# Attention stage: DMA issue moved to the sync engine, head-0 loads over two queues, the low-part subtraction shared per step; conv group loop unrolled

A Trainium2 kernel in raw Bass, reviewed for correctness before it was run.

## The reference

~~~python
import numpy as np
import jax
import jax.numpy as jnp
def _softmax(x, axis=-1):
    return jax.nn.softmax(x, axis=axis)
def _gelu(x):
    return jax.nn.gelu(x, approximate=True)
def _silu(x):
    return jax.nn.silu(x)
def _sigmoid(x):
    return jax.nn.sigmoid(x)
def _layernorm(x, axis=-1, eps=1e-5):
    m = jnp.mean(x, axis=axis, keepdims=True)
    v = jnp.var(x, axis=axis, keepdims=True)
    return (x - m) / jnp.sqrt(v + eps)
def _scatter_add(tgt, idx, src, axis=0):
    return tgt.at[idx].add(src)
def _segment_sum(src, seg, n):
    return jax.ops.segment_sum(src, seg, n)
kernel_name = 'mk_conv_seq_d2_conv_nchw384_ce5685'
def setup_inputs(seed: int = 0):
    np.random.seed(seed)
    _w = jnp.asarray
    def _rec_inputs():
        import jax
        import jax.numpy as jnp
        _gk = jax.random.key(seed)
        x = -0.0005058 + 1 * jax.random.normal(jax.random.fold_in(_gk, 1), (4, 384, 48, 48), jnp.float32)
        return x
    x = _rec_inputs()
    def _L0_conv_setup():
        import jax, jax.numpy as jnp
        import numpy as np
        from jax import lax
        DIM = 384
        NUM_HEADS = 8
        HEAD_DIM = DIM // NUM_HEADS
        KS = 7
        LN_EPS = 1e-06
        BN_EPS = 1e-05
        def _layernorm(t, g, b):
            mu = jnp.mean(t, axis=-1, keepdims=True)
            var = jnp.mean(jnp.square(t - mu), axis=-1, keepdims=True)
            return (t - mu) * lax.rsqrt(var + LN_EPS) * g + b
        key = jax.random.key(seed)
        ks = jax.random.split(key, 8)
        B, C, H, W = (4, DIM, 48, 48)
        x = jax.random.normal(ks[0], (B, C, H, W), dtype=jnp.float32)
        conv_w = jax.random.normal(ks[1], (C, 1, KS, KS), dtype=jnp.float32) * (1.0 / KS)
        bn_gamma = jnp.ones((C,), jnp.float32)
        bn_beta = jnp.zeros((C,), jnp.float32)
        bn_mean = jnp.zeros((C,), jnp.float32)
        bn_var = jnp.ones((C,), jnp.float32)
        ln_gamma = jnp.ones((C,), jnp.float32)
        ln_beta = jnp.zeros((C,), jnp.float32)
        qkv_w = jax.random.normal(ks[2], (3 * C, C), dtype=jnp.float32) * C ** (-0.5)
        qkv_b = jnp.zeros((3 * C,), jnp.float32)
        proj_w = jax.random.normal(ks[3], (C, C), dtype=jnp.float32) * C ** (-0.5)
        proj_b = jnp.zeros((C,), jnp.float32)
        return dict(x=x, conv_w=conv_w, bn_gamma=bn_gamma, bn_beta=bn_beta, bn_mean=bn_mean, bn_var=bn_var, ln_gamma=ln_gamma, ln_beta=ln_beta, qkv_w=qkv_w, qkv_b=qkv_b, proj_w=proj_w, proj_b=proj_b)
    _L0_conv_all = _L0_conv_setup()
    _L0_conv_in = {k: v for k, v in _L0_conv_all.items() if k in ('conv_w', 'bn_gamma', 'bn_beta', 'bn_mean', 'bn_var', 'ln_gamma', 'ln_beta', 'qkv_w', 'qkv_b', 'proj_w', 'proj_b', )}
    del _L0_conv_all
    def _L1_conv_setup():
        import jax, jax.numpy as jnp
        import numpy as np
        C = 384
        H = 4 * C
        EPS_LN = 1e-06
        EPS_GRN = 1e-06
        key = jax.random.key(seed)
        ks = jax.random.split(key, 8)
        x = jax.random.normal(ks[0], (32, C, 28, 28), dtype=jnp.float32)
        dw_w = jax.random.normal(ks[1], (C, 1, 7, 7), dtype=jnp.float32) * 0.02
        dw_b = jnp.zeros((C,), dtype=jnp.float32)
        ln_g = jnp.ones((C,), dtype=jnp.float32)
        ln_b = jnp.zeros((C,), dtype=jnp.float32)
        w1 = jax.random.normal(ks[2], (C, H), dtype=jnp.float32) * 0.02
        b1 = jnp.zeros((H,), dtype=jnp.float32)
        grn_g = jnp.zeros((H,), dtype=jnp.float32)
        grn_b = jnp.zeros((H,), dtype=jnp.float32)
        w2 = jax.random.normal(ks[3], (H, C), dtype=jnp.float32) * 0.02
        b2 = jnp.zeros((C,), dtype=jnp.float32)
        return {'x': x, 'dw_w': dw_w, 'dw_b': dw_b, 'ln_g': ln_g, 'ln_b': ln_b, 'w1': w1, 'b1': b1, 'grn_g': grn_g, 'grn_b': grn_b, 'w2': w2, 'b2': b2}
    _L1_conv_all = _L1_conv_setup()
    _L1_conv_in = {k: v for k, v in _L1_conv_all.items() if k in ('dw_w', 'dw_b', 'ln_g', 'ln_b', 'w1', 'b1', 'grn_g', 'grn_b', 'w2', 'b2', )}
    del _L1_conv_all
    return {
        "x": x,
        "L0_conv_conv_w": _L0_conv_in["conv_w"],
        "L0_conv_bn_gamma": _L0_conv_in["bn_gamma"],
        "L0_conv_bn_beta": _L0_conv_in["bn_beta"],
        "L0_conv_bn_mean": _L0_conv_in["bn_mean"],
        "L0_conv_bn_var": _L0_conv_in["bn_var"],
        "L0_conv_ln_gamma": _L0_conv_in["ln_gamma"],
        "L0_conv_ln_beta": _L0_conv_in["ln_beta"],
        "L0_conv_qkv_w": _L0_conv_in["qkv_w"],
        "L0_conv_qkv_b": _L0_conv_in["qkv_b"],
        "L0_conv_proj_w": _L0_conv_in["proj_w"],
        "L0_conv_proj_b": _L0_conv_in["proj_b"],
        "L1_conv_dw_w": _L1_conv_in["dw_w"],
        "L1_conv_dw_b": _L1_conv_in["dw_b"],
        "L1_conv_ln_g": _L1_conv_in["ln_g"],
        "L1_conv_ln_b": _L1_conv_in["ln_b"],
        "L1_conv_w1": _L1_conv_in["w1"],
        "L1_conv_b1": _L1_conv_in["b1"],
        "L1_conv_grn_g": _L1_conv_in["grn_g"],
        "L1_conv_grn_b": _L1_conv_in["grn_b"],
        "L1_conv_w2": _L1_conv_in["w2"],
        "L1_conv_b2": _L1_conv_in["b2"],
    }
def reference(x, L0_conv_conv_w, L0_conv_bn_gamma, L0_conv_bn_beta, L0_conv_bn_mean, L0_conv_bn_var, L0_conv_ln_gamma, L0_conv_ln_beta, L0_conv_qkv_w, L0_conv_qkv_b, L0_conv_proj_w, L0_conv_proj_b, L1_conv_dw_w, L1_conv_dw_b, L1_conv_ln_g, L1_conv_ln_b, L1_conv_w1, L1_conv_b1, L1_conv_grn_g, L1_conv_grn_b, L1_conv_w2, L1_conv_b2):
    import jax
    import jax.numpy as jnp
    def _L0_conv_ref(x, conv_w, bn_gamma, bn_beta, bn_mean, bn_var, ln_gamma, ln_beta, qkv_w, qkv_b, proj_w, proj_b):
        import jax, jax.numpy as jnp
        import numpy as np
        from jax import lax
        DIM = 384
        NUM_HEADS = 8
        HEAD_DIM = DIM // NUM_HEADS
        KS = 7
        LN_EPS = 1e-06
        BN_EPS = 1e-05
        def _layernorm(t, g, b):
            mu = jnp.mean(t, axis=-1, keepdims=True)
            var = jnp.mean(jnp.square(t - mu), axis=-1, keepdims=True)
            return (t - mu) * lax.rsqrt(var + LN_EPS) * g + b
        B, C, H, W = x.shape
        N = H * W
        nh, hd = (NUM_HEADS, HEAD_DIM)
        scale = hd ** (-0.5)
        x_flat = x.reshape(B, C, N).transpose(0, 2, 1)
        local = lax.conv_general_dilated(x, conv_w, window_strides=(1, 1), padding='SAME', dimension_numbers=('NCHW', 'OIHW', 'NCHW'), feature_group_count=C)
        inv = bn_gamma * lax.rsqrt(bn_var + BN_EPS)
        local = local * inv[None, :, None, None] + (bn_beta - bn_mean * inv)[None, :, None, None]
        local_flat = local.reshape(B, C, N).transpose(0, 2, 1)
        x_norm = _layernorm(x_flat, ln_gamma, ln_beta)
        qkv = x_norm @ qkv_w.T + qkv_b
        qkv = qkv.reshape(B, N, 3, nh, hd).transpose(2, 0, 3, 1, 4)
        q, k, v = (qkv[0], qkv[1], qkv[2])
        local_q = _layernorm(local_flat, ln_gamma, ln_beta).reshape(B, N, nh, hd).transpose(0, 2, 1, 3)
        q = q + local_q
        attn = jax.nn.softmax(jnp.einsum('bhnd,bhmd->bhnm', q, k) * scale, axis=-1)
        out = jnp.einsum('bhnm,bhmd->bhnd', attn, v)
        out = out.transpose(0, 2, 1, 3).reshape(B, N, C)
        out = out @ proj_w.T + proj_b
        out = x_flat + out
        return out.transpose(0, 2, 1).reshape(B, C, H, W)
    def _L1_conv_ref(x, dw_w, dw_b, ln_g, ln_b, w1, b1, grn_g, grn_b, w2, b2):
        import jax, jax.numpy as jnp
        import numpy as np
        C = 384
        H = 4 * C
        EPS_LN = 1e-06
        EPS_GRN = 1e-06
        residual = x
        y = jax.lax.conv_general_dilated(x, dw_w, window_strides=(1, 1), padding=[(3, 3), (3, 3)], dimension_numbers=('NCHW', 'OIHW', 'NCHW'), feature_group_count=C)
        y = y + dw_b[None, :, None, None]
        y = jnp.transpose(y, (0, 2, 3, 1))
        mu = jnp.mean(y, axis=-1, keepdims=True)
        var = jnp.mean(jnp.square(y - mu), axis=-1, keepdims=True)
        y = (y - mu) * jax.lax.rsqrt(var + EPS_LN) * ln_g + ln_b
        y = jnp.einsum('bhwc,cf->bhwf', y, w1) + b1
        y = jax.nn.gelu(y, approximate=False)
        gx = jnp.sqrt(jnp.sum(jnp.square(y), axis=(1, 2), keepdims=True))
        nx = gx / (jnp.mean(gx, axis=-1, keepdims=True) + EPS_GRN)
        y = grn_g * (y * nx) + grn_b + y
        y = jnp.einsum('bhwf,fc->bhwc', y, w2) + b2
        y = jnp.transpose(y, (0, 3, 1, 2))
        return residual + y
    def _gn(v, G=32, eps=1e-5):
        B_, C_, H_, W_ = v.shape
        g = v.reshape(B_, G, C_ // G, H_, W_)
        m = jnp.mean(g, axis=(2, 3, 4), keepdims=True)
        s = jnp.var(g, axis=(2, 3, 4), keepdims=True)
        return ((g - m) / jnp.sqrt(s + eps)).reshape(v.shape)
    def _ln_c(v, eps=1e-6):
        m = jnp.mean(v, axis=1, keepdims=True)
        s = jnp.var(v, axis=1, keepdims=True)
        return (v - m) / jnp.sqrt(s + eps)
    def _ln_t(v, eps=1e-5):
        m = jnp.mean(v, axis=-1, keepdims=True)
        s = jnp.var(v, axis=-1, keepdims=True)
        return (v - m) / jnp.sqrt(s + eps)
    def _to_tokens(v):
        B_, C_, H_, W_ = v.shape
        return v.reshape(B_, C_, H_ * W_).transpose(0, 2, 1)
    def _from_tokens(t, like):
        B_, C_, H_, W_ = like.shape
        return t.transpose(0, 2, 1).reshape(B_, C_, H_, W_)
    x = _L0_conv_ref(x, L0_conv_conv_w, L0_conv_bn_gamma, L0_conv_bn_beta, L0_conv_bn_mean, L0_conv_bn_var, L0_conv_ln_gamma, L0_conv_ln_beta, L0_conv_qkv_w, L0_conv_qkv_b, L0_conv_proj_w, L0_conv_proj_b)
    x = _L1_conv_ref(x, L1_conv_dw_w, L1_conv_dw_b, L1_conv_ln_g, L1_conv_ln_b, L1_conv_w1, L1_conv_b1, L1_conv_grn_g, L1_conv_grn_b, L1_conv_w2, L1_conv_b2)
    return x
_drawn_inputs = setup_inputs
def setup_inputs(seed=0):
    import zlib
    import numpy as np
    out = dict(_drawn_inputs(seed))
    spreads = {'L0_conv_bn_gamma': (1.0, 0.6),
     'L0_conv_bn_beta': (0.0, 0.8),
     'L0_conv_bn_mean': (0.0, 0.8),
     'L0_conv_bn_var': (1.0, 0.6),
     'L0_conv_ln_gamma': (1.0, 0.2),
     'L0_conv_ln_beta': (0.0, 0.1),
     'L0_conv_qkv_b': (0.0, 0.1),
     'L0_conv_proj_b': (0.0, 0.1),
     'L1_conv_dw_b': (0.0, 0.1),
     'L1_conv_ln_g': (1.0, 0.2),
     'L1_conv_ln_b': (0.0, 0.463),
     'L1_conv_b1': (0.0, 0.1),
     'L1_conv_grn_g': (0.0, 0.282),
     'L1_conv_grn_b': (0.0, 0.1),
     'L1_conv_b2': (0.0, 0.1)}
    factors = {}
    for name, (base, spread) in spreads.items():
        noise = np.random.default_rng([zlib.crc32(name.encode()), seed]).standard_normal(out[name].shape)
        drawn = base * np.exp(spread * noise) if base else spread * noise
        out[name] = jnp.asarray(drawn.astype(out[name].dtype))
    for name, factor in factors.items():
        out[name] = (out[name] * factor).astype(out[name].dtype)
    return out
~~~

## The kernel before

This version passed the check below.

Parts that the change does not touch are left out, as marked.

~~~python
from contextlib import ExitStack
from itertools import product
import numpy as np
import concourse.bass as bass
from concourse import mybir
from concourse.alu_op_type import AluOpType as ALU
F32 = mybir.dt.float32
F32R = mybir.dt.float32r
ACT = mybir.ActivationFunctionType
AX = mybir.AxisListType
B, C, H, W = 4, 384, 48, 48
N = H * W
P = 128
CT = C // P
HEADS, HD = 8, 48
CHUNK = 384
NCH = N // CHUNK
FH = 4 * C
FT = FH // P
PR, PW = 8, 4
PS = PR * PW
PC = P // PS
PG = C // PC
RB, WB = H // PR, W // PW
RUN = RB * WB
TALL = (RB + 1) * WB
TAPS = 6 * PS
KS = 7
LATE = KS // 2
HALF_S = PS // 2
HALF_N = HALF_S * RUN
EARLY_S = LATE * PW
# ... lines 33 to 38 left out
def shared_consts(nc, ctx):
    ident = ctx.enter_context(nc.sbuf_tensor("ident", [P, P], F32))
    ones = ctx.enter_context(nc.sbuf_tensor("ones", [P, P], F32))
    made = ctx.enter_context(nc.semaphore("consts_made"))
    with nc.Block() as block:
        @block.gpsimd
        def _(pool):
            pool.memset(ident[:], 0.0).then_inc(made, 1)
            pool.memset(ones[:], 1.0).then_inc(made, 1)
            pool.wait_ge(made, 2)
            pool.affine_select(out=ident[:], in_=ident[:], compare_op=ALU.not_equal, fill=1.0, base=0,
                               pattern=[[-1, P]], channel_multiplier=1).then_inc(made, 1)
    return ident, ones
def half_pieces(n):
    return ((HALF_S, PS, WB),) if n % 2 else ((0, EARLY_S, 0), (EARLY_S, HALF_S, WB))
def at_least(eng, sem, count):
    if not isinstance(count, int) or count > 0:
        eng.wait_ge(sem, count)
def conv_stage(nc, tag, src, taps, affine, dst, nb=B):
    TURN = 18
    FULL_TURNS = (PG - 3) // TURN
    REST = 3 + FULL_TURNS * TURN
    with ExitStack() as ctx:
        def sb(name, shape, dt=F32):
            return ctx.enter_context(nc.sbuf_tensor(f"{tag}_{name}", shape, dt))
        def psum(name, shape):
            return ctx.enter_context(nc.psum_tensor(f"{tag}_{name}", shape, F32))
        def sem(name):
            return ctx.enter_context(nc.semaphore(f"{tag}_{name}"))
        band_raw = sb("band_raw", [P, 3, 6, PC, PS])
        band_hi = sb("band_hi", [P, 3, 6, PC, PS], F32R)
        band_lo = sb("band_lo", [P, 3, 6, PC, PS], F32R)
        x_raw = sb("x_raw", [P, 3, nb, RB, WB])
        x_hi = sb("x_hi", [P, 3, WB + 2, RB + 2, nb], F32R)
# ... lines 73 to 81 left out
        stored = [sem(f"stored{k}") for k in range(3)]
        par_in, zeroed, bn_sd, bn_dve = sem("par_in"), sem("zeroed"), sem("bn_sd"), sem("bn_dve")
        raw_zeroed = sem("raw_zeroed")
        x_hi_made, x_lo_made = sem("x_hi_made"), sem("x_lo_made")
        band_hi_made, band_lo_made = sem("band_hi_made"), sem("band_lo_made")
        conv_done, res_made = sem("conv_done"), sem("res_made")
        src_v = (src.rearrange("(g c) s b n -> g (c s) b n", c=PC) if len(src.shape) == 4 else
                 src.rearrange("b (g c) (s n) -> g (c s) b n", c=PC, s=PS))
        dst_v = dst.rearrange("(g c) s b n -> g (c s) (b n)", c=PC)
        batch_norm = affine.shape[1] == 4
        steps_bn = 4 if batch_norm else 2
        def groups(eng, body):
            for g in range(3):
                body(g, g)
            with eng.Fori(0, FULL_TURNS) as i:
                for k in range(TURN):
                    body(i * TURN + 3 + k, k % 3)
            for g in range(REST, PG):
                body(g, g % 3)
        def inner(t, k):
            return t[:, k, 1:WB + 1, 1:RB + 1, :]
        def within(g):
            return not isinstance(g, int) or g < PG
        def uses(g, k):
            return (g - k) // 3
        block = ctx.enter_context(nc.Block())
        @block.sync
        def _(sp):
            def load(g):
                k, use = g % 3, g // 3
                at_least(sp, x_lo_made, g - 2)
                sp.dma_start(x_raw[:, k].rearrange("p b r w -> p b (r w)"), src_v[g]).then_inc(x_in[k], 16)
                at_least(sp, band_lo_made, g - 2)
                if g < 3:
                    sp.wait_ge(raw_zeroed, g + 1)
# ... lines 117 to 125 left out
            for k in range(3):
                sp.wait_ge(stored[k], PG // 3 * 16)
        @block.scalar
        def _(act):
# ... lines 130 to 133 left out
            def finish(g, k):
                act.wait_ge(conv_done, g + 1)
                at_least(act, stored[k], uses(g, k) * 16)
                act.activation(res[:, k].rearrange("p b r w -> p w r b"), acc[:, k, 0:nb * (RB + 1) * WB].rearrange(
                    "p (w r b) -> p w r b", r=RB + 1, b=nb), ACT.Identity,
                               scale=scale[:, bass.ds(g, 1)], bias=shift[:, bass.ds(g, 1)]).then_inc(res_made, 1)
            def store(g, k):
                act.wait_ge(res_made, g + 1)
                act.dma_start(dst_v[g], res[:, k].rearrange("p b r w -> p (b r w)")).then_inc(stored[k], 16)
            def body(g, k):
                if within(g + 1):
# ... lines 145 to 163 left out
        def _(dve):
            def band(g, k):
                dve.wait_ge(band_hi_made, g + 1)
                at_least(dve, conv_done, g - 2)
                dve.tensor_tensor(band_lo[:, k], band_raw[:, k], f32(band_hi[:, k]), ALU.subtract).then_inc(band_lo_made, 1)
            def body(g, k):
                at_least(dve, conv_done, g - 2)
                dve.wait_ge(x_hi_made, g + 1)
                dve.tensor_tensor(inner(x_lo, k), x_raw[:, k].rearrange("p b r w -> p w r b"), f32(inner(x_hi, k)),
                                  ALU.subtract).then_inc(x_lo_made, 1)
                if within(g + 1):
                    band(g + 1, (k + 1) % 3)
# ... lines 176 to 179 left out
            if batch_norm:
# ... lines 181 to 186 left out
                dve.wait_ge(bn_dve, 3)
                dve.tensor_tensor(shift[:], par[:, 1], tmp[:, 2], ALU.subtract).then_inc(bn_dve, 1)
            else:
                dve.memset(scale[:], 1.0).then_inc(bn_dve, 1)
# ... lines 191 to 194 left out
        @block.gpsimd
        def _(pool):
            for k in range(3):
                pool.memset(band_raw[:, k], 0.0).then_inc(raw_zeroed, 1)
                pool.wait_ge(raw_zeroed, k + 1)
        @block.tensor
        def _(pe):
# ... lines 202 to 216 left out
def qkv_stage(nc, ident, x, local, ln_g, ln_b, wv_in, wqk_in, qb, kb, q_outs, k_outs, v_out, nb=B):
    S = nb * NCH
    NT = CHUNK // P
    OUTS = NT + 2 * CT
    with ExitStack() as ctx:
        def sb(name, shape, dt=F32):
            return ctx.enter_context(nc.sbuf_tensor(f"n_{name}", shape, dt))
        def psum(name, shape):
            return ctx.enter_context(nc.psum_tensor(f"n_{name}", shape, F32))
        def sem(name):
            return ctx.enter_context(nc.semaphore(f"n_{name}"))
# ... lines 228 to 266 left out
        L_PARTS = (PIECES_0 * CT * 16, PIECES_1 * CT * 16)
        block = ctx.enter_context(nc.Block())
        def flat(t):
            return t[:].rearrange("p t n -> p (t n)")
        def chunks(eng, body):
            for it in range(NCH):
                body(it, it)
# ... lines 274 to 282 left out
        def _(sp):
            def cols(t, s):
                return t[s // NCH, :, :, (s % NCH) * CHUNK:(s % NCH + 1) * CHUNK]
            def local_half(n):
                k = n % 2
                at_least(sp, to_tok, (n - 1) * 6 * NT)
                for first, last, at in half_pieces(n):
                    for t in range(CT):
                        sp.dma_start(lc[:, k, t, (first - k * HALF_S) * RUN:(last - k * HALF_S) * RUN].rearrange(
                            "p (s n) -> p s n", n=RUN), local[t * P:(t + 1) * P, first:last, n // 2, at:at + RUN]).then_inc(l_in[k], 16)
            sp.dma_start(xc[:, 0], cols(xs, 0)).then_inc(x_in, 16)
            local_half(0)
            sp.dma_start(gam[:], ln_g.rearrange("(t p) -> p t", p=P), allow_slow_non_contiguous=True).then_inc(par_in, 16)
            sp.dma_start(bet[:], ln_b.rearrange("(t p) -> p t", p=P), allow_slow_non_contiguous=True).then_inc(par_in, 16)
            for i, src in ((0, qb), (1, kb)):
                sp.dma_start(qk_bias[:, i], src.rearrange("(t p) -> p t", p=P), allow_slow_non_contiguous=True).then_inc(par_in, 16)
            sp.dma_start(wv_raw[:], wv_in).then_inc(par_in, 16)
            sp.dma_start(wqk_raw[:], wqk_in).then_inc(par_in, 16)
            for it in range(S + 3):
# ... lines 302 to 307 left out
                if it >= 3:
                    s = it - 3
                    at_least(sp, v_stored, s * 16)
                    sp.wait_ge(out_taken, s * OUTS + NT)
                    sp.dma_start(v_v[s // NCH, s % NCH], v[:, s % 2].rearrange("p t h two d -> p t (h two d)")).then_inc(v_stored, 16)
                    at_least(sp, k_stored, s * 32)
                    sp.wait_ge(out_taken, s * OUTS + NT + CT)
# ... lines 315 to 324 left out
        def _(dve):
# ... lines 326 to 341 left out
            def normal(which, j, t):
                dve.tensor_scalar(nrm[:, which, j % 2, t], ps_tok[:, t, 0:C], mv[:, t, 0:1], rstd[:, t:t + 1],
                                  ALU.subtract, ALU.mult).then_inc(normed, 1)
            def v_low(s, j, t):
                if t == 0:
                    at_least(dve, v_stored, (s - 1) * 16)
                dve.wait_ge(v_hi_made, s * NT + t + 1)
                dve.tensor_tensor(f32r(v[:, j % 2, t, :, 1, :]), slot(j, t).rearrange("p (h d) -> p h d", d=HD),
                                  v[:, j % 2, t, :, 0, :], ALU.subtract).then_inc(out_taken, 1)
            def k_low(s, j, t):
                if t == 0:
# ... lines 353 to 464 left out
        @block.gpsimd
        def _(pool):
            def body(it, j):
                s, n = it - 2, it - 1
                k, m = j % 2, (j + 1) % 2
                if earlier(it, 1):
                    at_least(pool, out_done, (n - 1) * OUTS)
                    for t in range(CT):
                        pool.wait_ge(hi_made, n * CT + t + 1)
                        pool.tensor_tensor(lo[:, m, t], full[:, m, t], f32(hi[:, m, t]), ALU.subtract).then_inc(lo_made, 1)
                if earlier(it, 2):
                    at_least(pool, q_stored, (s - 1) * 32)
                    for t in range(CT):
                        pool.wait_ge(q_hi_made, s * CT + t + 1)
                        pool.tensor_tensor(q_lo[:, k, t], q_full[:, k, t], f32(q_hi[:, k, t]), ALU.subtract).then_inc(q_lo_made, 1)
            chunks(pool, body)
        @block.tensor
        def _(pe):
            def tokens(u, src, first):
                at_least(pe, normed, u * NT)
                for t in range(NT):
# ... lines 486 to 513 left out
            def body(it, j):
# ... lines 515 to 527 left out
                if now(it):
                    half = j // 3
                    pe.wait_ge(l_in[half], (it // NCH + 1) * L_PARTS[half])
                    tokens(it * 2 + 1, lc[:, half], j % 3 * CHUNK)
                if earlier(it, 2):
# ... lines 533 to 539 left out
def norm_stage(nc, ident, src, ln_g, ln_b, dst, nb=B):
    S = nb * NCH
    NT = CHUNK // P
    with ExitStack() as ctx:
        def sb(name, shape, dt=F32):
            return ctx.enter_context(nc.sbuf_tensor(f"l_{name}", shape, dt))
        def psum(name, shape):
            return ctx.enter_context(nc.psum_tensor(f"l_{name}", shape, F32))
        def sem(name):
            return ctx.enter_context(nc.semaphore(f"l_{name}"))
# ... lines 550 to 564 left out
        RAW_PARTS = (PIECES_0 * CT * 16, PIECES_1 * CT * 16)
        dst_v = dst.rearrange("b (t p) n -> b p t n", p=P)
        block = ctx.enter_context(nc.Block())
        def chunks(eng, body):
            for it in range(NCH):
                body(it, it)
# ... lines 571 to 578 left out
        def _(sp):
            def half(n):
                k = n % 2
                at_least(sp, to_tok, (n - 1) * 3 * NT)
                for first, last, at in half_pieces(n):
                    for t in range(CT):
                        sp.dma_start(raw[:, k, t, (first - k * HALF_S) * RUN:(last - k * HALF_S) * RUN].rearrange(
                            "p (s n) -> p s n", n=RUN), src[t * P:(t + 1) * P, first:last, n // 2, at:at + RUN]).then_inc(raw_in[k], 16)
            half(0)
            for part, v in ((gam, ln_g), (bet, ln_b)):
                sp.dma_start(part[:], v.rearrange("(t p) -> p t", p=P), allow_slow_non_contiguous=True).then_inc(par_in, 16)
            half(1)
            for s in range(S):
# ... lines 592 to 594 left out
                sp.wait_ge(full_made, (s + 1) * CT)
                sp.dma_start(dst_v[s // NCH, :, :, (s % NCH) * CHUNK:(s % NCH + 1) * CHUNK], full[:, s % 2]).then_inc(stored, 16)
            sp.wait_ge(stored, S * 16)
        @block.vector
        def _(dve):
            dve.memset(eps[:], 1e-6).then_inc(eps_made, 1)
            def body(it, j):
                if now(it):
# ... lines 603 to 614 left out
                    for t in range(NT):
                        dve.tensor_scalar(nrm[:, k, t], ps_tok[:, k, t, 0:C], mv[:, t, 0:1], rstd[:, t:t + 1],
                                          ALU.subtract, ALU.mult).then_inc(normed, 1)
            chunks(dve, body)
        @block.scalar
# ... lines 620 to 635 left out
        def _(pe):
            def body(it, j):
                if now(it):
                    half, k = j // 3, j % 2
                    pe.wait_ge(raw_in[half], (it // NCH + 1) * RAW_PARTS[half])
                    at_least(pe, normed, (it - 1) * NT)
                    for t in range(NT):
# ... lines 643 to 655 left out
def attend_stage(nc, ident, q_in, k_in, v_in, out, nb=B):
    NHEAD = nb * HEADS
    KT = N // P
    PAIRS = KT // 2
    STEPS = NCH * PAIRS
    LAG = 4
    SLOTS = 6
    QT = N // P
    HQ = QT // 2
    UNITS = QT * (NCH // 2)
    assert UNITS == STEPS and (2 * STEPS) % SLOTS == 0
    ROW = 2 * HD
    KB = 64
    MROW = KB + HD
    MAX_FROM = 12
    FOLD_0_AT = MAX_FROM + UNITS // 2 + 1
    FOLD_1_AT = MAX_FROM + 1
    TURN_LAG = 4
    MADE = 7
    TURN = 10
    AHEAD = STEPS - MAX_FROM
    assert (NHEAD - 2) % TURN == 0 and TURN % 2 == 0
    HALF = STEPS // 2
    COMB_AT = {PAIRS * c + PAIRS - 1 + LAG + 2: c for c in range(NCH)}
    LO_DVE = [n for n in range(STEPS) if n % 2 == 1]
    ON_DVE = {n: i for i, n in enumerate(LO_DVE)}
    ON_POOL = {n: i for i, n in enumerate(n for n in range(STEPS) if n not in ON_DVE)}
    with ExitStack() as ctx:
        def sb(name, shape, dt=F32):
            return ctx.enter_context(nc.sbuf_tensor(f"a_{name}", shape, dt))
        def psum(name, shape):
            return ctx.enter_context(nc.psum_tensor(f"a_{name}", shape, F32))
        def sem(name):
            return ctx.enter_context(nc.semaphore(f"a_{name}"))
        q = sb("q", [P, 2, N], F32R)
        k_hi = sb("k_hi", [P, 2, N], F32R)
        k_lo = sb("k_lo", [P, 2, N], F32R)
        v = sb("v", [P, 2, KT, ROW + 2], F32R)
        e_full = sb("e_full", [P, SLOTS, 2, CHUNK])
# ... lines 695 to 711 left out
        mx_fin = sem("mx_fin")
        row_turned, row_out, row_in = sem("row_turned"), sem("row_out"), [sem("row_in0"), sem("row_in1")]
        s_done, e_made = sem("s_done"), sem("e_made")
        e_hi_made, lo_dve, lo_pool = sem("e_hi_made"), sem("lo_dve"), sem("lo_pool")
        o_done, o_out, comb_done, r_made, o_made, stored = (sem("o_done"), sem("o_out"), sem("comb_done"),
                                                            sem("r_made"), sem("o_made"), sem("stored"))
        def by_head(t):
            return t.rearrange("b (h d) n -> b h d n", d=HD)
        qh_v, ql_v, kh_v, kl_v = (by_head(t) for t in (*q_in, *k_in))
        v_v = v_in.rearrange("b (t p) (h n) -> b h p t n", p=P, h=HEADS)
        out_v = out.rearrange("b (c t p) (h d) -> b h c p t d", p=P, t=3, d=HD)
        def wait_lo(eng, h, n):
            if n in ON_POOL:
                at_least(eng, lo_pool, h * len(ON_POOL) + ON_POOL[n] + 1)
            else:
                at_least(eng, lo_dve, h * len(ON_DVE) + ON_DVE[n] + 1)
        def slot(par, n):
            return (par * STEPS + n) % SLOTS
        def back(h, n, d):
            return (h, n - d) if n >= d else (h - 1, n - d + STEPS)
        def bodies(body, eng):
            body(-1, 1, main=False, prev=False, nxt=True)
            body(0, 0, main=True, prev=False, nxt=True)
            with eng.Fori(0, (NHEAD - 2) // TURN) as i:
                for j in range(1, TURN + 1):
                    body(i * TURN + j, j % 2, main=True, prev=True, nxt=True)
            body(NHEAD - 1, 1, main=True, prev=True, nxt=False)
            body(NHEAD, 0, main=False, prev=True, nxt=False)
        def max_bank(h, u):
            if isinstance(h, int) and h == 0 and u < AHEAD and u % 3:
                return ps_s[:, u % 3 - 1, :, 0:CHUNK]
            return ps_m[:, :, 0:CHUNK]
        def max_unit(h, par, n, main, nxt):
            if n >= MAX_FROM and nxt:
                return h + 1, 1 - par, n - MAX_FROM
            if n < MAX_FROM and main:
                return h, par, n + STEPS - MAX_FROM
            return None
        block = ctx.enter_context(nc.Block())
        @block.sync
        def _(sp):
            def load(g, first=False):
                b, h = g // HEADS, g % HEADS
                if first:
                    sp.wait_ge(made_dve, MADE)
                else:
                    sp.wait_ge(q_k_hi_in, g * 64)
                    at_least(sp, s_done, (g - 1) * STEPS)
                for first_row, src in ((0, qh_v), (KB, ql_v)):
                    sp.dma_start(f32(k_hi[first_row:first_row + HD, g % 2]), kh_v[b, h]).then_inc(q_k_hi_in, 16)
                    sp.dma_start(f32(q[first_row:first_row + HD, g % 2]), src[b, h]).then_inc(q_k_hi_in, 16)
                if first:
                    sp.wait_ge(made_k_lo, 4)
                else:
                    sp.wait_ge(k_lo_in, g * 32)
                for first_row in (0, KB):
                    sp.dma_start(f32(k_lo[first_row:first_row + HD, g % 2]), kl_v[b, h]).then_inc(k_lo_in, 16)
                if not first:
                    sp.wait_ge(v_in_sem, g * 16)
                    at_least(sp, o_done, (g - 1) * STEPS)
                sp.dma_start(f32(v[:, g % 2, :, 0:ROW]), v_v[b, h]).then_inc(v_in_sem, 16)
            load(0, first=True)
            for g in range(1, NHEAD):
                load(g)
        @block.gpsimd
        def _(pool):
            for g in range(2):
                pool.memset(f32(k_lo[32:64, g]), 0.0).then_inc(made_k_lo, 1)
                pool.memset(f32(k_lo[96:128, g]), 0.0).then_inc(made_k_lo, 1)
                pool.wait_ge(made_k_lo, g * 2 + 2)
            pool.memset(comb[:], 0.0).then_inc(made_pool, 1)
            pool.wait_ge(made_pool, 1)
            pool.affine_select(out=comb[:, 0:HD], in_=comb[:, 0:HD], compare_op=ALU.not_equal, fill=1.0, base=0,
                               pattern=[[-1, HD]], channel_multiplier=1).then_inc(made_pool, 1)
            pool.wait_ge(made_pool, 2)
            pool.affine_select(out=comb[:], in_=comb[:], compare_op=ALU.not_equal, fill=1.0, base=-HD,
                               pattern=[[-1, HD + 1]], channel_multiplier=1).then_inc(made_pool, 1)
            def body(h, par, main, prev, nxt):
                for n in range(STEPS):
                    if main and n in ON_POOL:
                        pool.wait_ge(e_hi_made, h * STEPS + n + 1)
                        at_least(pool, o_done, h * STEPS + n - SLOTS + 1)
                        e = slot(par, n)
                        pool.tensor_tensor(e_lo[:, e], e_full[:, e], f32(e_hi[:, e]), ALU.subtract).then_inc(lo_pool, 1)
            bodies(body, pool)
        @block.scalar
        def _(act):
            def hi_of(h, par, n):
                act.wait_ge(e_made, h * STEPS + n + 1)
                at_least(act, o_done, h * STEPS + n - SLOTS + 1)
                act.activation(e_hi[:, slot(par, n)], e_full[:, slot(par, n)], ACT.Copy).then_inc(e_hi_made, 1)
            def take_out(h, c):
                act.wait_ge(o_done, h * STEPS + PAIRS * (c + 1))
                at_least(act, comb_done, h * NCH + c - 1)
                act.activation(o_t[:, c % 2], ps_o[0:ROW + 1, 0:CHUNK], ACT.Copy).then_inc(o_out, 1)
            def store(h, c):
                act.wait_ge(o_made, h * NCH + c + 1)
                at_least(act, stored, (h * NCH + c) * 16)
                act.dma_start(out_v[h // HEADS, h % HEADS, c], o_tok[:, c % 2]).then_inc(stored, 16)
            def row_of_maxima(h, par, half):
                act.wait_ge(row_turned, h * 2 + half + 1)
                at_least(act, row_in[half], h * 16)
                act.activation(f32r(mx_row[:, half]), ps_x[0:HQ, 0:P], ACT.Copy, scale=-1.0).then_inc(row_out, 1)
                act.wait_ge(row_out, h * 2 + half + 1)
                act.dma_start(f32(q[MROW:MROW + 1, par, half * (N // 2):(half + 1) * (N // 2)]).rearrange(
                    "o (t p) -> o t p", p=P), mx_row[:, half]).then_inc(row_in[half], 16)
            act.wait_ge(made_dve, MADE)
            def body(h, par, main, prev, nxt):
                for n in range(STEPS):
                    c, r = divmod(n - LAG - 1, PAIRS)
                    if main and n >= LAG + PAIRS and r == PAIRS - 1:
                        take_out(h, c)
                    if prev and n == LAG:
                        take_out(h - 1, NCH - 1)
                    if main:
                        act.wait_ge(s_done, h * STEPS + n + 1)
                        p_h, p_n = back(h, n, SLOTS)
                        if prev or n >= SLOTS:
                            wait_lo(act, p_h, p_n)
                        act.activation(e_full[:, slot(par, n)], ps_s[:, n % 2, :, 0:CHUNK], ACT.Exp,
                                       scale=float(HD) ** -0.5).then_inc(e_made, 1)
                        if n >= 1:
                            hi_of(h, par, n - 1)
                    if n == 0 and prev:
                        hi_of(h - 1, 1 - par, STEPS - 1)
                    if nxt and n == FOLD_0_AT + TURN_LAG:
                        row_of_maxima(h + 1, 1 - par, 0)
                    if main and n == FOLD_1_AT + TURN_LAG:
                        row_of_maxima(h, par, 1)
                    if main and n - 4 in COMB_AT:
                        store(h, COMB_AT[n - 4])
                    if prev and n - 4 + STEPS in COMB_AT:
                        store(h - 1, COMB_AT[n - 4 + STEPS])
            bodies(body, act)
            act.wait_ge(stored, NHEAD * NCH * 16)
        @block.vector
        def _(dve):
            dve.memset(f32(v[:, :, :, ROW:ROW + 1]), 1.0).then_inc(made_dve, 1)
            for g in range(2):
                dve.memset(f32(q[32:64, g]), 0.0).then_inc(made_dve, 1)
                dve.memset(f32(k_hi[32:64, g]), 1.0).then_inc(made_dve, 1)
                dve.memset(f32(k_hi[96:128, g]), 1.0).then_inc(made_dve, 1)
            def lo_of(h, par, n):
                dve.wait_ge(e_hi_made, h * STEPS + n + 1)
                at_least(dve, o_done, h * STEPS + n - SLOTS + 1)
                e = slot(par, n)
                dve.tensor_tensor(e_lo[:, e], e_full[:, e], f32(e_hi[:, e]), ALU.subtract).then_inc(lo_dve, 1)
            def maxima(h, par, u):
                t, pair = divmod(u, NCH // 2)
                if u == 0:
                    at_least(dve, mx_fin, (h - 1) * 2)
                dve.wait_ge(mx_done[u % 2], h * HALF + u // 2 + 1)
                dve.tensor_reduce(mx_part[:, par, t, 2 * pair:2 * pair + 2], max_bank(h, u), AX.X,
                                  ALU.max).then_inc(mx_red[u % 2], 1)
            def fold(h, par, half):
                tiles = slice(half * HQ, (half + 1) * HQ)
                for odd in range(2):
                    dve.wait_ge(mx_red[odd], h * HALF + ((half + 1) * HALF + 1 - odd) // 2)
                at_least(dve, row_turned, (h - 1) * 2)
                dve.tensor_reduce(mx[:, par, tiles], mx_part[:, par, tiles], AX.X, ALU.max).then_inc(mx_fin, 1)
            def normalise(h, c):
                dve.wait_ge(comb_done, h * NCH + c + 1)
                at_least(dve, o_made, h * NCH + c - 1)
                sums = ps_x[:, 0:3 * (HD + 1)].rearrange("p (t d) -> p t d", d=HD + 1)
                dve.reciprocal(r_sum[:, c % 2, :].unsqueeze(2), sums[:, :, HD:HD + 1]).then_inc(r_made, 1)
                dve.wait_ge(r_made, h * NCH + c + 1)
                at_least(dve, stored, (h * NCH + c - 1) * 16)
                dve.tensor_tensor(o_tok[:, c % 2], sums[:, :, 0:HD],
                                  r_sum[:, c % 2, :].unsqueeze(2).to_broadcast([P, 3, HD]), ALU.mult).then_inc(o_made, 1)
            def body(h, par, main, prev, nxt):
                for n in range(STEPS):
                    unit = max_unit(h, par, n, main, nxt)
                    if unit is not None:
                        maxima(*unit)
                    if prev and n < 2 and n - 2 + STEPS in ON_DVE:
                        lo_of(h - 1, 1 - par, n - 2 + STEPS)
                    if main and n >= 2 and n - 2 in ON_DVE:
                        lo_of(h, par, n - 2)
                    if main and n in COMB_AT:
                        normalise(h, COMB_AT[n])
                    if prev and n + STEPS in COMB_AT:
                        normalise(h - 1, COMB_AT[n + STEPS])
                    if nxt and n == FOLD_0_AT:
                        fold(h + 1, 1 - par, 0)
                    if main and n == FOLD_1_AT:
                        fold(h, par, 1)
            bodies(body, dve)
        @block.tensor
        def _(pe):
            pe.wait_ge(made_pool, 3)
            pe.wait_ge(made_dve, MADE)
            pe.wait_ge(made_k_lo, 4)
            free = [None]
            def take_ps_x(sem_, count):
# ... lines 906 to 908 left out
            def maxima(h, par, u):
                t, pair = divmod(u, NCH // 2)
                if u == 0:
                    pe.wait_ge(q_k_hi_in, (h + 1) * 64)
                held = u - 3 if isinstance(h, int) and h == 0 and u < AHEAD else u - 1
                at_least(pe, mx_red[held % 2], h * HALF + held // 2 + 1)
# ... lines 915 to 920 left out
            def scores(h, par, n):
                c, r = divmod(n, PAIRS)
                cols = slice(c * CHUNK, (c + 1) * CHUNK)
                if n == 0:
                    pe.wait_ge(k_lo_in, (h + 1) * 32)
                if n in (0, HALF):
                    pe.wait_ge(row_in[n // HALF], (h + 1) * 16)
                at_least(pe, e_made, h * STEPS + n - 1)
                if isinstance(h, int) and h == 0 and n < 2:
                    for odd in range(2):
                        pe.wait_ge(mx_red[odd], AHEAD // 2)
                for t in range(2):
                    keys = slice((2 * r + t) * P, (2 * r + t + 1) * P)
                    for part in (k_hi, k_lo):
                        last = pe.matmul(ps_s[:, n % 2, t, 0:CHUNK], part[0:MROW + 1, par, keys], q[0:MROW + 1, par, cols],
                                         start=part is k_hi, stop=part is k_lo)
                last.then_inc(s_done, 1)
            def products(h, par, n):
                c, r = divmod(n, PAIRS)
                if n == 0:
                    pe.wait_ge(v_in_sem, (h + 1) * 16)
                if r == 0:
                    at_least(pe, o_out, h * NCH + c)
                pe.wait_ge(e_hi_made, h * STEPS + n + 1)
                wait_lo(pe, h, n)
                for j, part in enumerate((e_hi, e_lo)):
                    for t in range(2):
                        last = pe.matmul(ps_o[0:ROW + 1, 0:CHUNK], v[:, par, 2 * r + t, 0:ROW + 1], part[:, slot(par, n), t],
                                         start=r == 0 and j == 0 and t == 0, stop=r == PAIRS - 1 and j == 1 and t == 1)
                last.then_inc(o_done, 1)
            def combine(h, c):
                take_ps_x(o_made, h * NCH + c + 1)
# ... lines 953 to 956 left out
                last.then_inc(comb_done, 1)
            def turn(h, par, half):
                take_ps_x(row_out, h * 2 + half + 1)
                pe.wait_ge(mx_fin, h * 2 + half + 1)
                pe.transpose(ps_x[0:HQ, 0:P], mx[:, par, half * HQ:(half + 1) * HQ], ident[:]).then_inc(row_turned, 1)
            def body(h, par, main, prev, nxt):
                if prev:
                    free[0] = (o_made, (h - 1) * NCH + NCH - 1)
# ... lines 965 to 983 left out
def project_stage(nc, ident, o, w_in, v_bias, p_bias, x, y, nb=B):
    S = nb * NCH
    T3 = CHUNK // P
    with ExitStack() as ctx:
        def sb(name, shape, dt=F32):
            return ctx.enter_context(nc.sbuf_tensor(f"p_{name}", shape, dt))
        def psum(name, shape):
            return ctx.enter_context(nc.psum_tensor(f"p_{name}", shape, F32))
        def sem(name):
            return ctx.enter_context(nc.semaphore(f"p_{name}"))
# ... lines 994 to 1014 left out
        def _(sp):
            sp.dma_start(w_raw[:], w_in).then_inc(par_in, 16)
            sp.dma_start(vb[:], v_bias.rearrange("(t p) -> p t", p=P), allow_slow_non_contiguous=True).then_inc(par_in, 16)
            sp.dma_start(pb[:], p_bias.rearrange("(t p) -> p t", p=P), allow_slow_non_contiguous=True).then_inc(par_in, 16)
            for it in range(S + 2):
                if it < S:
                    at_least(sp, o_in, it * 16)
                    at_least(sp, turned, (it - 1) * CT)
                    sp.dma_start(o_tok[:, it % 2], o_v[it]).then_inc(o_in, 16)
                    at_least(sp, res_in, it * 16)
                    at_least(sp, y_made, (it - 2) * CT)
                    sp.dma_start(res[:, it % 3], x_v[it // NCH, :, :, (it % NCH) * CHUNK:(it % NCH + 1) * CHUNK]).then_inc(res_in, 16)
                if it >= 2:
                    s = it - 2
                    at_least(sp, stored, s * 16)
                    sp.wait_ge(y_made, s * CT + CT)
                    sp.dma_start(y_v[s // NCH, :, :, (s % NCH) * CHUNK:(s % NCH + 1) * CHUNK], yt[:, s % 2]).then_inc(stored, 16)
            sp.wait_ge(stored, S * 16)
        @block.scalar
        def _(act):
# ... lines 1035 to 1043 left out
        def _(dve):
            dve.wait_ge(w_split, 1)
            dve.tensor_tensor(w_lo[:].rearrange("p t n -> p (t n)"), w_raw[:], f32(w_hi[:]).rearrange("p t n -> p (t n)"),
                              ALU.subtract).then_inc(w_ready, 1)
            for it in range(S + 1):
                if it < S:
                    for t in range(CT):
                        dve.wait_ge(hi_made, it * CT + t + 1)
                        dve.scalar_tensor_tensor(out=o_lo[:, it % 2, t], in0=ps_t[:, t, 0:CHUNK], scalar=vb[:, t:t + 1],
                                                 in1=f32(o_hi[:, it % 2, t]), op0=ALU.add,
                                                 op1=ALU.subtract).then_inc(lo_made, 1)
                if it >= 1:
                    s = it - 1
# ... lines 1057 to 1086 left out
def mlp_stage(nc, ident, ones, n1, w1_src, w2_src, b1, grn_g, grn_b, b2, y, out, nb=B):
    with ExitStack() as ctx:
        def sb(name, shape, dt=F32):
            return ctx.enter_context(nc.sbuf_tensor(f"m_{name}", shape, dt))
        def psum(name, shape):
            return ctx.enter_context(nc.psum_tensor(f"m_{name}", shape, F32))
        def sem(name):
            return ctx.enter_context(nc.semaphore(f"m_{name}"))
        NF = NCH * FT
# ... lines 1096 to 1109 left out
        PIECE = FH // 4
# ... lines 1111 to 1118 left out
        USES = FT - 1
        def slot_used(eng, b, n):
            c, f = divmod(n - 2, FT)
            if n < 2:
                at_least(eng, y_done, b * NC3)
            elif f == FT - 1:
                eng.wait_ge(y_done, (b * NCH + c + 1) * CT)
            else:
                eng.wait_ge(h_used, (b * NCH + c) * USES + f + 1)
        SPLIT_AT = {0: 1, FT // 4: 2, FT // 2: 3, 2 * FT: 4}
        GRN = 6
        n1_v = n1.rearrange("b (t p) (s n) -> b s p t n", p=P, n=CHUNK)
        y_v = y.rearrange("b (t p) (s n) -> b s p t n", p=P, n=CHUNK)
        out_v = out.rearrange("b (t p) (s n) -> b s p t n", p=P, n=CHUNK)
        def images(eng, *parts):
            for part in parts:
                part(0)
# ... lines 1136 to 1334 left out
def build(nc, a, out):
    def scratch(name, shape):
        return nc.dram_tensor(name, shape, F32, kind="Internal").ap()
# ... lines 1338 to 1352 left out
def kernel(**inputs):
# ... lines 1354 to 1390 left out
    aps = {k: nc.dram_tensor("in_" + k, v.shape, F32, kind="ExternalInput").ap() for k, v in arrays.items()}
    out = nc.dram_tensor("out", (B, C, N), F32, kind="ExternalOutput").ap()
# ... lines 1393 to 1396 left out
~~~

## The change

The change takes the row-of-maxima and output DMAs off the scalar engine's stream, so that it runs only activations in the steady state, and has the sync engine issue them in one fixed order with the head loads. Head 0's loads start once the buffers of parity 0 are prepared, and are shared between the sync and scalar queues. The low-part subtraction of each step is cut in two, with GpSimd taking the first key tile and VectorE the second, in place of alternating whole steps. The conv stage replaces its runtime loop by a plain Python loop over all 96 groups.

~~~diff
--- before.py
+++ after.py
@@ -54,11 +54,8 @@
 def at_least(eng, sem, count):
     if not isinstance(count, int) or count > 0:
         eng.wait_ge(sem, count)
 def conv_stage(nc, tag, src, taps, affine, dst, nb=B):
-    TURN = 18
-    FULL_TURNS = (PG - 3) // TURN
-    REST = 3 + FULL_TURNS * TURN
     with ExitStack() as ctx:
         def sb(name, shape, dt=F32):
             return ctx.enter_context(nc.sbuf_tensor(f"{tag}_{name}", shape, dt))
         def psum(name, shape):
@@ -90,19 +87,14 @@
         dst_v = dst.rearrange("(g c) s b n -> g (c s) (b n)", c=PC)
         batch_norm = affine.shape[1] == 4
         steps_bn = 4 if batch_norm else 2
         def groups(eng, body):
-            for g in range(3):
-                body(g, g)
-            with eng.Fori(0, FULL_TURNS) as i:
-                for k in range(TURN):
-                    body(i * TURN + 3 + k, k % 3)
-            for g in range(REST, PG):
+            for g in range(PG):
                 body(g, g % 3)
         def inner(t, k):
             return t[:, k, 1:WB + 1, 1:RB + 1, :]
         def within(g):
-            return not isinstance(g, int) or g < PG
+            return g < PG
         def uses(g, k):
             return (g - k) // 3
         block = ctx.enter_context(nc.Block())
         @block.sync
@@ -676,11 +668,8 @@
     AHEAD = STEPS - MAX_FROM
     assert (NHEAD - 2) % TURN == 0 and TURN % 2 == 0
     HALF = STEPS // 2
     COMB_AT = {PAIRS * c + PAIRS - 1 + LAG + 2: c for c in range(NCH)}
-    LO_DVE = [n for n in range(STEPS) if n % 2 == 1]
-    ON_DVE = {n: i for i, n in enumerate(LO_DVE)}
-    ON_POOL = {n: i for i, n in enumerate(n for n in range(STEPS) if n not in ON_DVE)}
     with ExitStack() as ctx:
         def sb(name, shape, dt=F32):
             return ctx.enter_context(nc.sbuf_tensor(f"a_{name}", shape, dt))
         def psum(name, shape):
@@ -720,12 +709,10 @@
         qh_v, ql_v, kh_v, kl_v = (by_head(t) for t in (*q_in, *k_in))
         v_v = v_in.rearrange("b (t p) (h n) -> b h p t n", p=P, h=HEADS)
         out_v = out.rearrange("b (c t p) (h d) -> b h c p t d", p=P, t=3, d=HD)
         def wait_lo(eng, h, n):
-            if n in ON_POOL:
-                at_least(eng, lo_pool, h * len(ON_POOL) + ON_POOL[n] + 1)
-            else:
-                at_least(eng, lo_dve, h * len(ON_DVE) + ON_DVE[n] + 1)
+            at_least(eng, lo_pool, h * STEPS + n + 1)
+            at_least(eng, lo_dve, h * STEPS + n + 1)
         def slot(par, n):
             return (par * STEPS + n) % SLOTS
         def back(h, n, d):
             return (h, n - d) if n >= d else (h - 1, n - d + STEPS)
@@ -749,31 +736,52 @@
             return None
         block = ctx.enter_context(nc.Block())
         @block.sync
         def _(sp):
-            def load(g, first=False):
+            def load(g):
                 b, h = g // HEADS, g % HEADS
-                if first:
+                sp.wait_ge(q_k_hi_in, g * 64)
+                at_least(sp, s_done, (g - 1) * STEPS)
+                if g == 1:
                     sp.wait_ge(made_dve, MADE)
-                else:
-                    sp.wait_ge(q_k_hi_in, g * 64)
-                    at_least(sp, s_done, (g - 1) * STEPS)
                 for first_row, src in ((0, qh_v), (KB, ql_v)):
                     sp.dma_start(f32(k_hi[first_row:first_row + HD, g % 2]), kh_v[b, h]).then_inc(q_k_hi_in, 16)
                     sp.dma_start(f32(q[first_row:first_row + HD, g % 2]), src[b, h]).then_inc(q_k_hi_in, 16)
-                if first:
+                sp.wait_ge(k_lo_in, g * 32)
+                if g == 1:
                     sp.wait_ge(made_k_lo, 4)
-                else:
-                    sp.wait_ge(k_lo_in, g * 32)
                 for first_row in (0, KB):
                     sp.dma_start(f32(k_lo[first_row:first_row + HD, g % 2]), kl_v[b, h]).then_inc(k_lo_in, 16)
-                if not first:
-                    sp.wait_ge(v_in_sem, g * 16)
-                    at_least(sp, o_done, (g - 1) * STEPS)
+                sp.wait_ge(v_in_sem, g * 16)
+                at_least(sp, o_done, (g - 1) * STEPS)
                 sp.dma_start(f32(v[:, g % 2, :, 0:ROW]), v_v[b, h]).then_inc(v_in_sem, 16)
-            load(0, first=True)
-            for g in range(1, NHEAD):
-                load(g)
+            sp.wait_ge(made_dve, 4)
+            sp.dma_start(f32(k_hi[0:HD, 0]), kh_v[0, 0]).then_inc(q_k_hi_in, 16)
+            sp.dma_start(f32(q[0:HD, 0]), qh_v[0, 0]).then_inc(q_k_hi_in, 16)
+            sp.wait_ge(made_k_lo, 2)
+            sp.dma_start(f32(k_lo[0:HD, 0]), kl_v[0, 0]).then_inc(k_lo_in, 16)
+            sp.dma_start(f32(v[:, 0, :, 0:ROW]), v_v[0, 0]).then_inc(v_in_sem, 16)
+            def row(h, half):
+                sp.wait_ge(row_out, h * 2 + half + 1)
+                sp.dma_start(f32(q[MROW:MROW + 1, h % 2, half * (N // 2):(half + 1) * (N // 2)]).rearrange(
+                    "o (t p) -> o t p", p=P), mx_row[:, half]).then_inc(row_in[half], 16)
+            def store(h, c):
+                sp.wait_ge(o_made, h * NCH + c + 1)
+                at_least(sp, stored, (h * NCH + c) * 16)
+                sp.dma_start(out_v[h // HEADS, h % HEADS, c], o_tok[:, c % 2]).then_inc(stored, 16)
+            row(0, 0)
+            for h in range(NHEAD):
+                if h + 1 < NHEAD:
+                    load(h + 1)
+                if h:
+                    store(h - 1, NCH - 1)
+                row(h, 1)
+                for c in range(NCH - 1):
+                    if c == 3 and h + 1 < NHEAD:
+                        row(h + 1, 0)
+                    store(h, c)
+            store(NHEAD - 1, NCH - 1)
+            sp.wait_ge(stored, NHEAD * NCH * 16)
         @block.gpsimd
         def _(pool):
             for g in range(2):
                 pool.memset(f32(k_lo[32:64, g]), 0.0).then_inc(made_k_lo, 1)
@@ -787,13 +795,13 @@
             pool.affine_select(out=comb[:], in_=comb[:], compare_op=ALU.not_equal, fill=1.0, base=-HD,
                                pattern=[[-1, HD + 1]], channel_multiplier=1).then_inc(made_pool, 1)
             def body(h, par, main, prev, nxt):
                 for n in range(STEPS):
-                    if main and n in ON_POOL:
+                    if main:
                         pool.wait_ge(e_hi_made, h * STEPS + n + 1)
                         at_least(pool, o_done, h * STEPS + n - SLOTS + 1)
                         e = slot(par, n)
-                        pool.tensor_tensor(e_lo[:, e], e_full[:, e], f32(e_hi[:, e]), ALU.subtract).then_inc(lo_pool, 1)
+                        pool.tensor_tensor(e_lo[:, e, 0], e_full[:, e, 0], f32(e_hi[:, e, 0]), ALU.subtract).then_inc(lo_pool, 1)
             bodies(body, pool)
         @block.scalar
         def _(act):
             def hi_of(h, par, n):
@@ -803,20 +811,17 @@
             def take_out(h, c):
                 act.wait_ge(o_done, h * STEPS + PAIRS * (c + 1))
                 at_least(act, comb_done, h * NCH + c - 1)
                 act.activation(o_t[:, c % 2], ps_o[0:ROW + 1, 0:CHUNK], ACT.Copy).then_inc(o_out, 1)
-            def store(h, c):
-                act.wait_ge(o_made, h * NCH + c + 1)
-                at_least(act, stored, (h * NCH + c) * 16)
-                act.dma_start(out_v[h // HEADS, h % HEADS, c], o_tok[:, c % 2]).then_inc(stored, 16)
             def row_of_maxima(h, par, half):
                 act.wait_ge(row_turned, h * 2 + half + 1)
                 at_least(act, row_in[half], h * 16)
                 act.activation(f32r(mx_row[:, half]), ps_x[0:HQ, 0:P], ACT.Copy, scale=-1.0).then_inc(row_out, 1)
-                act.wait_ge(row_out, h * 2 + half + 1)
-                act.dma_start(f32(q[MROW:MROW + 1, par, half * (N // 2):(half + 1) * (N // 2)]).rearrange(
-                    "o (t p) -> o t p", p=P), mx_row[:, half]).then_inc(row_in[half], 16)
-            act.wait_ge(made_dve, MADE)
+            act.wait_ge(made_dve, 4)
+            act.dma_start(f32(k_hi[KB:KB + HD, 0]), kh_v[0, 0]).then_inc(q_k_hi_in, 16)
+            act.dma_start(f32(q[KB:KB + HD, 0]), ql_v[0, 0]).then_inc(q_k_hi_in, 16)
+            act.wait_ge(made_k_lo, 2)
+            act.dma_start(f32(k_lo[KB:KB + HD, 0]), kl_v[0, 0]).then_inc(k_lo_in, 16)
             def body(h, par, main, prev, nxt):
                 for n in range(STEPS):
                     c, r = divmod(n - LAG - 1, PAIRS)
                     if main and n >= LAG + PAIRS and r == PAIRS - 1:
@@ -837,14 +842,9 @@
                     if nxt and n == FOLD_0_AT + TURN_LAG:
                         row_of_maxima(h + 1, 1 - par, 0)
                     if main and n == FOLD_1_AT + TURN_LAG:
                         row_of_maxima(h, par, 1)
-                    if main and n - 4 in COMB_AT:
-                        store(h, COMB_AT[n - 4])
-                    if prev and n - 4 + STEPS in COMB_AT:
-                        store(h - 1, COMB_AT[n - 4 + STEPS])
             bodies(body, act)
-            act.wait_ge(stored, NHEAD * NCH * 16)
         @block.vector
         def _(dve):
             dve.memset(f32(v[:, :, :, ROW:ROW + 1]), 1.0).then_inc(made_dve, 1)
             for g in range(2):
@@ -854,9 +854,9 @@
             def lo_of(h, par, n):
                 dve.wait_ge(e_hi_made, h * STEPS + n + 1)
                 at_least(dve, o_done, h * STEPS + n - SLOTS + 1)
                 e = slot(par, n)
-                dve.tensor_tensor(e_lo[:, e], e_full[:, e], f32(e_hi[:, e]), ALU.subtract).then_inc(lo_dve, 1)
+                dve.tensor_tensor(e_lo[:, e, 1], e_full[:, e, 1], f32(e_hi[:, e, 1]), ALU.subtract).then_inc(lo_dve, 1)
             def maxima(h, par, u):
                 t, pair = divmod(u, NCH // 2)
                 if u == 0:
                     at_least(dve, mx_fin, (h - 1) * 2)
@@ -882,11 +882,11 @@
                 for n in range(STEPS):
                     unit = max_unit(h, par, n, main, nxt)
                     if unit is not None:
                         maxima(*unit)
-                    if prev and n < 2 and n - 2 + STEPS in ON_DVE:
+                    if prev and n < 2:
                         lo_of(h - 1, 1 - par, n - 2 + STEPS)
-                    if main and n >= 2 and n - 2 in ON_DVE:
+                    if main and n >= 2:
                         lo_of(h, par, n - 2)
                     if main and n in COMB_AT:
                         normalise(h, COMB_AT[n])
                     if prev and n + STEPS in COMB_AT:
~~~

## The check

The check is the build for the chip, then a run in the instruction-level simulator with its race detector on. The run must end, and the outputs must be finite and agree with the reference within bounds. The ways it can end:

A. it passes
B. a data race: two accesses to the same memory (SBUF, PSUM or DRAM) that nothing orders, a PSUM bank conflict among them
C. a semaphore race: a wait that different increments can meet, or an increment or clear that is not ordered with a wait and can change what the wait sees
D. deadlock or hang: instructions wait on each other for ever, whether the build finds the cycle, the simulator stops, or the run times out
E. NaN or inf turns up in an output or on the way
F. wrong values: finite, but they differ from the reference by more than the check allows
G. a read of memory that was never written or still holds another tile's data, or an access out of bounds
H. the build refuses the kernel: no space, an operand or instruction that the hardware rules do not allow, or a check of the builder such as low-precision accumulation
I. the chip stops the program with an error

## The review, before the run

Constants: `STEPS`=54, `PAIRS`=9, `NCH`=6, `SLOTS`=6, `LAG`=4, `NHEAD`=32, `FOLD_0_AT`=40, `FOLD_1_AT`=13. `COMB_AT` holds steps 14, 23, 32, 41, 50 and 59, the last being step 5 of the next body.

**Sync engine order (least trusted).** One in-order stream now holds loads, rows and stores, so any wait placed too early could close a cycle.
- `load(h+1)` needs `s_done` ≥ 54h, reached when head h-1's scores end. It also needs `o_done` ≥ 54h, reached about step 4 of body h. PE needs its q/k part only at step 12.
- `store(h-1, 5)` follows the normalise at step 5 of body h.
- `row(h, 1)` follows the ACT copy at step 17. PE needs it at step 27.
- `store(h, 0..2)` follow DVE steps 14, 23 and 32.
- `row(h+1, 0)` follows ACT step 44. By then `store(h, 2)` has been issued, and normalise(h, 4) at step 50 needs only stores through (h, 2).
- normalise(h, 5) needs stores through (h, 3), which precede the next `load`.
- At the start, `row(0, 0)` holds back `load(1)`, but body -1 needs only head 0.
- At the end, `row(32, 0)` and `load(32)` are skipped, `store(31, 5)` follows, and SP waits for 192·16.

No cycle found.

**Head-0 loads.** DVE increments `made_dve` in order: v ones, q[32:64,0], k_hi[32:64,0], k_hi[96:128,0]. A count of 4 therefore covers everything under parity 0. Pool waits on `made_k_lo` after each pair, so 2 means parity 0. `load(1)` still waits for `MADE` and 4. The parity-1 memsets still running touch other columns.

**Shared DMA counts.** `q_k_hi_in` gets two increments from each queue, 64 in all. `k_lo_in` gets 32. `load(1)` waits for 64 and 32 before adding more, and PE waits for the same totals. No partial count is used.

**Row of maxima.** ACT writes `mx_row` after `at_least(act, row_in[half], h * 16)`, so the previous DMA has read it. SP waits for `row_out` ≥ 2h+half+1, which matches ACT's order. Row 112 of q was last read by head h-2's scores; `load(h)`, earlier on SP, waited for `s_done` ≥ 54(h-1). The loads write rows 0:48 and 64:112, so they do not overlap row 112.

**e_lo split.** Pool does tile 0 of every n in the main body, giving `lo_pool` = 54h+n+1. DVE does n=0..51 in the main body, and 52 and 53 in the next body under `prev and n < 2`, giving the same count. Body 32 with `prev` supplies head 31's last two.
- `wait_lo` now waits on both counters. PE uses it before products, ACT before refilling `e_full`.
- `e_hi` reuse follows, because `hi_of(n)` comes after that wait and also waits on `o_done`.
- Both e_lo writers wait for `o_done` ≥ 54h+n-5, so products n-6 have read the slot.
- DVE's lag of two steps is the one odd steps already had. lo_of(n-2) needs ACT step n-1 and PE step n-4, and products need it at PE step n+2. No new cycle appears for even n.

**Stores.** Each waits for all earlier ones, so `stored` is unambiguous. DVE still waits for the store of the `o_tok` slot it reuses. The closing wait moved to SP with the DMAs. No other buffer relied on ACT's old `o_made` wait: `o_t` has `comb_done`, `ps_o` has `o_out`, and `ps_x` is handed over by PE's `take_ps_x`.

**Conv.** `PG`=96, and 3 + 5·18 + 3 covered the same groups, with g%3 equal to the old k. `within` and `uses` on integers give the same values. The program grows, but the work executed is the same.

**Uninitialised data and numerics.** Filler rows 48:64 and row 112 of k_hi and k_lo are set before use. Arithmetic, dtypes and DMA patterns are unchanged.

Remaining doubts are an omitted line that uses a removed name, and the larger program.

A 88%, B 3%, C 2%, D 3%, E 0.5%, F 1%, G 0.5%, H 1.5%, I 0.5%

Forecast: A

## The result

The version passed the check. It also gave the right result on a Trainium2 chip.

## Which parts matter

Each of these was run through the same check:

- the change without its part at lines 807 to 818 (from `def store(h, c):`) of the kernel before: deadlocked ("DeadlockException: Deadlock detected! / simulate(): machine quiescent with 59 timeline(s) still parked — deadlock: /   core 0 I-11061: parked on SemWait { wait: SyncWait { sync_type: semaphore, id: 159, ant_name: Some("a_row_out"), wait_mode: sem_ge_imm, wait_value: Some(1), wait_reg: None }, receive_overhead_ns: 0 }")

## Why

The whole version ran to the end with the race detector on, so the places below held. The one run with a part left out decides only the first of them.

**Head 0's loads on two queues.** PE's first maxima unit waits at `pe.wait_ge(q_k_hi_in, (h + 1) * 64)`, which is 64 for head 0. SP's two early DMAs give 32, and ACT's two, for rows `KB:KB + HD`, give the other 32. `k_lo_in` is made up the same way, 16 from each queue.

The run without lines 807 to 818 keeps ACT's old lines there and so has no ACT loads. `q_k_hi_in` can then reach only 32.
- In SP's order, the two early DMAs come first, then `row(0, 0)` with its wait on `row_out` ≥ 1, and only then `load(1)`. That load could add more, but it itself waits for `g * 64` = 64.
- PE, in its body -1, stops at 64 before any maximum of head 0.
- DVE's fold of head 0 therefore never runs, PE never reaches the transpose that raises `row_turned`, and ACT waits for `row_turned` before the activation that raises `row_out`.

SP waits for ACT, ACT for PE, and PE for loads that no one issues in time. The message shows a wait on `a_row_out` for 1, which fits `row(0, 0)`. It prints one of 59 parked timelines, so the missing increments are inferred from the counts. That variant also left the row DMA in both streams, a fault it never reached.

**The early start counts.** Four `made_dve` increments in DVE order are the ones column of `v` and the three memsets of parity 0. The last, `k_hi[96:128, 0]`, overlaps ACT's load into rows 64 to 111. A wait for 3 would leave those two writes unordered (not run). Parity 1 keeps its full waits under `if g == 1`.

**SP's single order.** No wait may be for a result that itself depends on a DMA behind it in the stream.
- `row(h, 1)` stands before the stores of head h. PE's scores need it at n = 27. ACT's `take_out(h, 2)` is at its step 31, after ACT has waited for those scores. Were `row(h, 1)` behind `store(h, 2)`, SP would wait for a result that itself needs the row (not run, and it rests on the combine, whose lines are left out, using `o_t`).
- `row(h + 1, 0)` stands before `store(h, 3)`. It waits for ACT step 44. `normalise(h, 4)` needs stores only through (h, 2), and `normalise(h, 5)` only through (h, 3), so the delay closes no cycle.
- `store(h - 1, NCH - 1)` stands after `load(h + 1)`. The load waits for `o_done` ≥ 54h, which does not depend on that store.

**Row buffers.** ACT rewrites `mx_row[:, half]` only after `at_least(act, row_in[half], h * 16)`, so the DMA, now on SP, has read it. SP writes row 112 of `q` after the load of the same head, which waited for the last scores on that parity.

**The split of e_lo.** Pool counts one per step, 54 per head. DVE counts 52 in the main body and two under `if prev and n < 2`, also 54. `wait_lo` now waits for both counters at `h * STEPS + n + 1`, for PE before the products and for ACT before it refills `e_full`. Waiting for one only would leave the other half of the slot without a direct wait (not run).

**Conv.** The plain loop covers the same 96 groups, since 3 + 90 + 3 = 96, with the same g % 3. The passing build settles the doubt about program size.

The evidence does not settle which single waits are tight, nor whether the new arrangement is faster.

## On a chip

A right result on Trainium2 is shown, so for this version and the run made values are not left open. The gain in time is: the skill page on SBUF says a VectorE instruction with two SBUF inputs and a GpSimd instruction that reads SBUF contend for a shared port, one blocking the other, and both halves of `e_lo` are now made by such instructions; no timing is shown.

## The review in hindsight

The review was right. Its deciding steps were the totals across two queues, "`q_k_hi_in` gets two increments from each queue, 64 in all", and the walk along SP's new order with step numbers for most of its waits. The left-out run confirms the first: with ACT's share gone, the run parks on `a_row_out`.

The review also noted that "`row(0, 0)` holds back `load(1)`, but body -1 needs only head 0". It did not spell out the consequence, that SP cannot supply a missing head-0 increment later. That is an unstated step and not an error. Its statements on PE's lag rest partly on lines left out above, and the passing run is consistent with them.

## What to carry to other kernels

When the DMAs behind one semaphore are divided between two queues, add up each queue's increments against the full count the consumer waits for, and check that none of them sits behind a wait which needs that consumer. The DMA skill page says only the full count shows that all data landed. When DMAs from several engines are merged into one in-order stream, place each wait against the work that depends on the DMAs behind it. A deadlock message may name a wait several links away from the missing increment, so follow the chain back by code order.
